# A change to a kernel

A Trainium2 kernel in raw Bass. Each change is traced through the code before it is run; then its result is given, and at the end why.

## The inputs

From the reference program:

~~~python
kernel_name = 'mk_macaron_d2_jaxref_r8_f95d7f'
~~~

The reference program's inputs, by name, type and shape:

~~~text
L0_attn_x: float32 [32, 256, 128]
L0_attn_Wq: float32 [128, 128]
L0_attn_bq: float32 [128]
L0_attn_Wd: float32 [128, 32]
L0_attn_bd: float32 [32]
L0_attn_Wu: float32 [32, 256]
L0_attn_bu: float32 [256]
L0_attn_Wo: float32 [128, 128]
L0_attn_bo: float32 [128]
L0_ffn_weight: float32 [128, 128]
L0_ffn_aux_weight1: float32 [128, 128]
L0_ffn_aux_weight2: float32 [128, 128]
L0_ffn_bias: float32 [128]
L1_attn_Q: float32 [64, 128, 16]
L1_attn_K: float32 [64, 128, 16]
L1_attn_V: float32 [64, 128, 16]
L1_attn_W: float32 [128, 64, 16]
L1_ffn_w_freq_real: float32 [128, 128]
L1_ffn_w_freq_imag: float32 [128, 128]
L1_ffn_bias: float32 [128]
~~~

## The kernel

This version passes the check below. Parts that the changes do not touch are left out, as marked.

~~~python
import concourse.bass as bass
import numpy as np
from concourse import mybir
from contextlib import ExitStack
F32 = mybir.dt.float32
F32R = mybir.dt.float32r
BF16 = mybir.dt.bfloat16
ALU = mybir.AluOpType
ACT = mybir.ActivationFunctionType
AX = mybir.AxisListType
B, T, D = 32, 256, 128
P = 128
TILES = B * T // P
BT = T // P
G = 16
GT = TILES // G
GB = B // G
GW = GT * D
H0, R = 16, 32
E0 = D // H0
H, DQ, DV = 16, 64, 64
PAIRS = H // 2
# ... lines 23 to 26 left out
OUT_SCALE = 1.0 / H
# ... lines 28 to 39 left out
def count(n):
    return n.i * n.step + n.base if isinstance(n, Count) else n
# ... lines 42 to 46 left out
    last = (G - LEAD) // 2
    before = []
# ... lines 49 to 61 left out
        before = stages
    for t in range(G - LEAD, G):
        turn(before, t)
def batches(eng, batch):
    batch(0, 0, first=True)
    batch(1, 1)
    with eng.bass.Fori(1, B // 2 - 1, engines=[eng.engine], head_slot={eng.engine: 0}) as i:
        for j in range(2):
            batch(Count(i, 2, j), j)
    batch(B - 2, 0)
    batch(B - 1, 1, last=True)
def has_batch(b):
    return isinstance(b, Count) or b < B
def above_0(n):
    return isinstance(n, Count) or n > 0
def build(nc, x, Wq, bq, Wd, bd, Wu, bu, Wo, bo, W1, W2, W3, ffn_bias, Q, K, V, W, w_re, w_im, fft_bias, dft, out):
    ctx = ExitStack()
    with ctx:
        def sb(name, shape, dt=F32):
            return ctx.enter_context(nc.sbuf_tensor(name, shape, dt))
        def sem(name):
            return ctx.enter_context(nc.semaphore(name))
        x_all = sb("x_all", [P, TILES * D])
        ident = sb("ident", [P, P])
        mask = sb("mask", [P, T])
        ones_bf = sb("ones_bf", [P, 512], BF16)
        head_mask = sb("head_mask", [P, GB, P])
        wq_s = sb("wq_s", [P, D]); wd_s = sb("wd_s", [P, R]); wu_s = sb("wu_s", [R, 2 * D])
        bd_s = sb("bd_s", [R, 1]); wo_s = sb("wo_s", [P, D])
        w123_s = sb("w123_s", [P, 3, D]); wre_s = sb("wre_s", [P, D]); wim_s = sb("wim_s", [P, D])
# ... lines 92 to 98 stand in the diff
        wt_s = sb("wt_s", [P, 3, D])
        w23 = sb("w23", [P, D]); wc = sb("wc", [P, D])
        wkv_hi = sb("wkv_hi", [P, 2 * D], F32R); wkv_lo = sb("wkv_lo", [P, 2 * D], F32R)
        wq_hi = sb("wq_hi", [P, D], F32R); wq_lo = sb("wq_lo", [P, D], F32R); bq_col = sb("bq_col", [P, 1])
        abT = sb("abT", [P, 2, D]); circ = sb("circ", [P, D])
        bias_bf = sb("bias_bf", [P, 5 * D], BF16)
        kvrow = sb("kvrow", [1, 2 * D])
# ... lines 106 to 112 stand in the diff
        neg_mean = sb("neg_mean", [P, 2, GT]); shift = sb("shift", [P, 2, GT])
        act_pause = sb("act_pause", [P, 2])
        pause = sb("pause", [P, 7])
        z_bst = sb("z_bst", [P, BT, 6]); z_mv = sb("z_mv", [P, BT, 2]); z_veps = sb("z_veps", [P, BT])
        z_rstd = sb("z_rstd", [P, BT]); z_xn = sb("z_xn", [P, BT * D]); z_xT = sb("z_xT", [P, T])
# ... lines 118 to 139 stand in the diff
        pool_const = sem("pool_const");
        su_pe = sem("su_pe"); su_ev = sem("su_ev"); su_row = sem("su_row"); bias_ready = sem("bias_ready")
        su_hi = sem("su_hi"); su_lo = sem("su_lo"); w_heads_ready = sem("w_heads_ready")
        stats_done = sem("stats_done"); mv_ready = sem("mv_ready")
        pool_step = sem("pool_step"); rstd_ready = sem("rstd_ready")
        shift_ready = sem("shift_ready"); neg_mean_ready = sem("neg_mean_ready")
        xn_ready = sem("xn_ready"); xn_act_ready = sem("xn_act_ready"); tr_done = sem("tr_done"); xT_ready = sem("xT_ready"); xllo_ready = sem("xllo_ready"); wlin_ready = sem("wlin_ready")
        mm_done = sem("mm_done"); th_ready = sem("th_ready"); x_ready = sem("x_ready")
        q_done = sem("q_done"); kv_done = sem("kv_done"); ek_ready = sem("ek_ready"); eq_ready = sem("eq_ready"); v0_ready = sem("v0_ready"); phk_ready = sem("phk_ready"); phq_ready = sem("phq_ready")
        ctx_done = sem("ctx_done"); cbd_ready = sem("cbd_ready"); nd_done = sem("nd_done")
        den_ready = sem("den_ready"); zr_ready = sem("zr_ready"); y0_ready = sem("y0_ready"); y0t_done = sem("y0t_done"); yT0_ready = sem("yT0_ready")
        qk_done = sem("qk_done"); qk_out = sem("qk_out"); qkhi_ready = sem("qkhi_ready"); qklo_ready = sem("qklo_ready")
# ... lines 152 to 158 stand in the diff
        z_rstd_ready = sem("z_rstd_ready"); z_xn_ready = sem("z_xn_ready"); z_tr_done = sem("z_tr_done")
        z_xT_ready = sem("z_xT_ready"); out_ready = sem("out_ready"); out_done = sem("out_done")
        block = ctx.enter_context(nc.Block())
        FFN_LOADS, SMALL_LOADS, BIAS_LOADS = 3, 9, 4
        X_LOADS = (0, 2, 5, G)
        def xg(g, t=0, n=GT):
            return x_all[:, bass.ds(count(g * GW + t * D), n * D)]
        def xb(b, t=0, n=BT):
            return x_all[:, bass.ds(count(b * (BT * D) + t * D), n * D)]
# ... lines 168 to 173 left out
        V_BANKS, W_BANKS = (4, 7), (0, 6)
        BANK_QK, BANK_S, BANK_X, BANK_T, BANK_Y = 0, 1, 5, 6, 7
        FIRST_V_BANKS = (BANK_X, BANK_T)
        FFN1, LIN, FFN2, SPEC1 = range(4)
        SOFT = 4 * G
        ACT_TILES = {FFN1: 2, LIN: 3, FFN2: 2, SPEC1: 2}
# ... lines 180 to 186 stand in the diff
            def tiles_of(a, b0, b1):
                return a[b0:b1].rearrange("b (t p) d -> p (b t) d", p=P)
            for k, w in enumerate((W1, W2, W3)):
                sp.dma_start(w123_s[:, k, :], w).then_inc(in_ffn, 16)
            for loaded, g0, g1 in zip(in_x, X_LOADS, X_LOADS[1:]):
# ... lines 192 to 195 left out
                sp.dma_start(x_all[:, g0 * GW:g1 * GW].rearrange("p (t d) -> p t d", d=D), tiles_of(x, g0 * GB, g1 * GB)).then_inc(loaded, 16)
# ... lines 197 to 207 left out
        def _(pool):
            nc.gpsimd.memset(ident[:], 0.0).then_inc(pool_step, 1)
# ... lines 210 to 219 left out
            nc.gpsimd.affine_select(out=mask[:], in_=mask[:], compare_op=ALU.is_ge, fill=MASKED, base=P,
                                    pattern=[[-1, T]], channel_multiplier=1).then_inc(pool_const, 1)
# ... lines 222 to 228 left out
            def inv_std(n, j, w):
# ... lines 230 to 234 left out
                if w == GT:
                    nc.gpsimd.tensor_tensor(neg_mean[:, j, :], mv[:, j, :, 0], minus_1[:], ALU.mult).then_inc(neg_mean_ready, 1)
# ... lines 237 to 239 left out
                if w == GT:
                    pool.wait_ge(rstd_ready, count(n + 1))
                    pool.wait_ge(neg_mean_ready, count(n + 1))
                    nc.gpsimd.tensor_tensor(shift[:, j, :], neg_mean[:, j, :], rstd[:, j, :], ALU.mult).then_inc(shift_ready, 1)
            def g_inv_std(phase):
                return lambda g, j: inv_std(g + phase * G, j, GT)
            phases(pool, [[(5, g_inv_std(phase))] for phase in (FFN1, LIN, FFN2, SPEC1)])
            def scale_probs(n, j, buf):
                pool.wait_ge(rinv_ready, count(n + 1))
                r = rinv[:, j, :].rearrange("p (h q) -> p h q", h=2)
                nc.gpsimd.tensor_tensor(pr[:, buf, :, 0, :], pr[:, buf, :, 0, :],
                                        r[:, :, 0:1].to_broadcast([P, 2, P]), ALU.mult)
                nc.gpsimd.tensor_tensor(pr[:, buf, :, 1:3, :].rearrange("p h b k -> p h (b k)"),
                                        pr[:, buf, :, 1:3, :].rearrange("p h b k -> p h (b k)"),
                                        r[:, :, 1:2].to_broadcast([P, 2, 2 * P]), ALU.mult).then_inc(pn_ready, 1)
            pool.wait_ge(in_vw, 32)
            nc.gpsimd.tensor_copy(w_heads.rearrange("d (h v) -> d h v", h=H),
                                  w_raw.rearrange("d (v h) -> d h v", h=H)).then_inc(w_heads_ready, 1)
            def z_inv_std(b):
                pool.wait_ge(z_mv_ready, count(b + 1))
                if above_0(b):
                    pool.wait_ge(z_xn_ready, count(BT * b))
                nc.gpsimd.tensor_tensor(z_veps[:], z_mv[:, :, 1], eps_t[:, 0:BT], ALU.add).then_inc(z_veps_ready, 1)
                pool.wait_ge(z_veps_ready, count(b + 1))
# ... lines 264 to 277 stand in the diff
            nc.vector.memset(bias_bf[:], 0.0)
            nc.vector.memset(kvrow[:], 0.0)
            steps = [0]
            def rowstep(ins):
                steps[0] += 1
                ins.then_inc(su_row, 1)
                dve.wait_ge(su_row, count(steps[0]))
            def split(cur, at, n):
                for part in range(3):
                    piece = bias_bf[32 * part:32 * part + 1, at:at + n]
                    rowstep(nc.vector.tensor_copy(piece, cur))
                    if part < 2:
                        nxt = rest[:, part, 0:n]
                        rowstep(nc.vector.tensor_copy(nxt, piece))
                        rowstep(nc.vector.tensor_tensor(nxt, cur, nxt, ALU.subtract))
                        cur = nxt
            def bias_parts():
                dve.wait_ge(in_bias, 16 * BIAS_LOADS)
                rowstep(nc.vector.tensor_scalar(rows[:, FFT_B:FFT_B + D], rows[:, FFT_B:FFT_B + D], 0.5, None, ALU.mult))
                split(rows[:, 0:3 * D], 0, 3 * D)
                nc.vector.memset(kvrow[:, 0:1], 0.0).then_inc(bias_ready, 1)
            def bias_of_keys_values():
                dve.wait_ge(su_ev, 5)
                nc.vector.tensor_tensor(wkv_lo[:], ps[:, 4, 0:2 * D], wkv_hi[:].bitcast(F32), ALU.subtract)
                nc.vector.tensor_tensor(wq_lo[:], wq_s[:], wq_hi[:].bitcast(F32), ALU.subtract).then_inc(wlin_ready, 1)
# ... lines 303 to 330 left out
            def g_stats(phase):
                def f(g, j):
                    if phase == FFN1 and isinstance(g, int) and g in X_LOADS:
                        dve.wait_ge(in_x[X_LOADS.index(g)], 16)
# ... lines 335 to 338 left out
            def add_tanh(k):
                def f(g, j):
                    dve.wait_ge(th_ready, count(g + (k * G + 1)))
                    nc.vector.scalar_tensor_tensor(out=xg(g), in0=th[:, j, :], scalar=0.5, in1=xg(g),
                                                   op0=ALU.mult, op1=ALU.add).then_inc(x_ready, 1)
# ... lines 344 to 361 left out
            def x_lin_low(g, j):
# ... lines 363 to 366 left out
                nc.vector.tensor_tensor(xl_lo[:, j, :], ps[:, 0, :], xl_hi[:, j, :].bitcast(F32), ALU.subtract).then_inc(xllo_ready, 1)
            def context_mask(g, j):
# ... lines 369 to 373 left out
                nc.vector.tensor_tensor(cbd[:, :, P:], head_mask[:].rearrange("p b (h e) -> p b h e", e=E0)[:, :, :, 0],
                                        c[:, :, P:P + 1].to_broadcast([P, GB, H0]), ALU.mult).then_inc(cbd_ready, 1)
            def z_and_y(g, j):
# ... lines 377 to 383 left out
                nc.vector.tensor_tensor(y0[:].rearrange("p t (h e) -> p t h e", e=E0),
                                        num_den[:, :, 0:P].rearrange("p t (h e) -> p t h e", e=E0),
                                        zr[:].unsqueeze(3).to_broadcast([P, GT, H0, E0]), ALU.mult).then_inc(y0_ready, 1)
# ... lines 387 to 396 left out
            def x_low(b, j):
# ... lines 398 to 400 left out
                nc.vector.tensor_tensor(x_lo[:, j, :], ps[:, BANK_X, 0:T], x_hi[:, j, :].bitcast(F32), ALU.subtract).then_inc(xlo_ready, 1)
            def qk_low(n, j):
# ... lines 403 to 405 left out
                nc.vector.tensor_tensor(qk_lo[:, j], qk_raw[:, P:] if j == 0 else ps[:, BANK_QK, P:],
                                        qk_hi[:, j].bitcast(F32), ALU.subtract).then_inc(qklo_ready, 1)
# ... lines 408 to 424 left out
            def probs_T(n, j):
                dve.wait_ge(pt_done, count(n + 1))
                if above_0(n - 1):
                    dve.wait_ge(pv_done, count(n - 1))
                nc.vector.tensor_copy(pT[:, j].rearrange("p h b q -> p (h b q)")[:, 0:512],
                                      ps[:, BANK_T, :]).then_inc(pTa_ready, 1)
            def values_copy(b, j, c):
                dve.wait_ge(v_done, count(4 * b + (c + 1)))
                if c == 0:
                    if above_0(PAIRS * (b - 1)):
                        dve.wait_ge(pv_done, count(PAIRS * (b - 1)))
                nc.vector.tensor_copy(vv[:, j, c % 2, 512 * (c // 2):512 * (c // 2) + 512], ps[:, BANK_X, :]).then_inc(v_ready, 1)
            def add_z(b, w_after=None):
                dve.wait_ge(w_done, count(b + 1 if w_after is None else w_after))
                nc.vector.tensor_tensor(xb(b), ps[:, BANK_X, 0:BT * D], xb(b), ALU.add).then_inc(x_ready, 1)
            def add_spectral(b, w_after):
                dve.wait_ge(w_done, count(w_after))
                nc.vector.tensor_tensor(xb(b), ps[:, BANK_X, BT * D:], xb(b), ALU.add).then_inc(out_ready, 1)
            def z_stats(b):
                dve.wait_ge(x_ready, count(b + (SOFT + 1)))
                nc.vector.memset(pause[:, 6:7], 0.0)
                for t in range(BT):
# ... lines 447 to 450 left out
                for t in range(BT):
                    last = nc.vector.bn_aggr(z_mv[:, t, :], z_bst[:, t, :])
                last.then_inc(z_mv_ready, 1)
            def z_norm(b, t):
# ... lines 455 to 458 left out
                nc.vector.tensor_scalar(z_xn[:, t * D:(t + 1) * D], xb(b, t, 1), z_mv[:, t, 0:1],
                                        z_rstd[:, t:t + 1], ALU.subtract, ALU.mult).then_inc(z_xn_ready, 1)
            def qk_weights_low():
                for i in range(4):
                    dve.wait_ge(su_hi, count(i + 1))
                    at = slice(512 * (i % 2), 512 * (i % 2) + 512)
                    nc.vector.scalar_tensor_tensor(out=wqk_lo[:, i // 2, at], in0=ps[:, i, :], scalar=QK_SCALES[i // 2],
                                                   in1=wqk_hi[:, i // 2, at].bitcast(F32),
                                                   op0=ALU.mult, op1=ALU.subtract).then_inc(su_lo, 1)
            def v_low():
                for i in range(2):
# ... lines 470 to 481 stand in the diff
            mask_scores(0, 0)
            mask_scores(1, 1)
            def batch(b, jb, first=False, last=False):
                for p in range(0, PAIRS, 2):
# ... lines 486 to 489 left out
                    if p == LN_TURN and has_batch(b + 2):
                        ln_soft_stats(b + 2, jb)
                    if p == Z_TURN and not first:
                        z_stats(b - 1)
                    if p == X_TURN and not last:
                        x_low(b + 1, 1 - jb)
                    if p == 0:
                        values_copy(b, jb, 2)
                    if p == V_TURN and not last:
                        values_copy(b + 1, 1 - jb, 0)
                    if not (first and p == 0):
                        probs_T(n - 1, 1)
# ... lines 502 to 504 left out
                        z_norm(b - 2, 1)
                    if p + 1 == LN_TURN + 3 and has_batch(b + 2):
# ... lines 507 to 517 stand in the diff
                        mask_scores(n + 3, 1)
            batches(dve, batch)
            z_norm(B - 2, 0)
            z_norm(B - 2, 1)
            probs_T(B * PAIRS - 1, 1)
            add_spectral(B - 2, B)
            add_z(B - 1, B + 1)
            z_stats(B - 1)
            z_norm(B - 1, 0)
            z_norm(B - 1, 1)
            add_spectral(B - 1, B + 2)
        @block.scalar
        def _(act):
# ... lines 531 to 535 left out
            nc.scalar.copy(wt_s[:, 0:2, :].rearrange("p a d -> p (a d)"), ps[:, 0, 0:2 * D]).then_inc(su_ev, 1)
            act.wait_ge(su_pe, 2)
            nc.scalar.copy(w23[:], ps[:, 2, 0:D]).then_inc(su_ev, 1)
            act.wait_ge(su_pe, 3)
            nc.scalar.copy(wc[:], ps[:, 3, 0:D]).then_inc(su_ev, 1)
            def small_out():
                act.wait_ge(su_pe, 4)
                nc.scalar.copy(wt_s[0:R, 2, :], ps[0:R, 2, 0:D])
                nc.scalar.copy(abT[:, 0, :], ps[:, 3, 0:D])
                nc.scalar.mul(abT[:, 1, :], ps[:, 3, D:2 * D], -1.0).then_inc(su_ev, 1)
                act.wait_ge(su_pe, 5)
                nc.scalar.copy(wkv_hi[:], ps[:, 4, 0:2 * D])
                nc.scalar.copy(wq_hi[:], wq_s[:])
                nc.scalar.mul(circ[:], ps[:, 2, D:2 * D], 0.5 / D).then_inc(su_ev, 1)
            def qk_weights_high():
                for i in range(4):
                    act.wait_ge(su_pe, count(6 + i))
                    nc.scalar.mul(wqk_hi[:, i // 2, 512 * (i % 2):512 * (i % 2) + 512], ps[:, i, :], QK_SCALES[i // 2]).then_inc(su_hi, 1)
            def v_high():
                for i in range(2):
                    act.wait_ge(su_pe, count(10 + i))
                    nc.scalar.copy(v_hi[:, 512 * i:512 * i + 512], ps[:, V_BANKS[i], :]).then_inc(su_hi, 1)
# ... lines 558 to 564 stand in the diff
                    act.wait_ge(shift_ready, count(n + 1))
                    if above_0(n - 1):
                        act.wait_ge(tr_done, count(n - 1))
                    nc.scalar.copy(act_pause[:, j:j + 1], shift[:, j, 0:1])
                    for t in range(GT - ACT_TILES[phase], GT):
# ... lines 570 to 573 left out
            def xT_out(phase):
                def f(g, j):
# ... lines 576 to 582 left out
                    if phase == LIN:
                        nc.scalar.copy(xl_hi[:, j, :], ps[:, 0, :]).then_inc(xT_ready, 1)
                    else:
                        nc.scalar.copy(xT[:, j, :], ps[:, j, :]).then_inc(xT_ready, 1)
# ... lines 587 to 594 left out
            def exp_k(g, j):
# ... lines 596 to 598 left out
                nc.scalar.activation(ek[:], kv[:, :, 0:P], ACT.Exp, bias=-1.0).then_inc(ek_ready, 1)
            def values_lin(g, j):
                if above_0(g):
                    act.wait_ge(ctx_done, count(g))
                nc.scalar.copy(vones[:, :, 0:P], kv[:, :, P:2 * P]).then_inc(v0_ready, 1)
            def exp_q(g, j):
# ... lines 605 to 608 left out
                nc.scalar.activation(rq[:], ps[:, LIN_Q, :], ACT.Relu, bias=bq_col[:]).then_inc(eq_ready, 1)
            def y0T_out(g, j):
                act.wait_ge(y0t_done, count(g + 1))
                act.wait_ge(mm_done, count(g + G))
                nc.scalar.copy(yT0[:], ps[:, y_turned(g), :]).then_inc(yT0_ready, 1)
# ... lines 614 to 618 left out
            def x_high(b, j):
# ... lines 620 to 622 left out
                nc.scalar.copy(x_hi[:, j, :], ps[:, BANK_X, 0:T]).then_inc(xhi_ready, 1)
            def qk_whole(n):
                act.wait_ge(qk_done, count(n + 1))
                if above_0(n - 1):
                    act.wait_ge(qklo_ready, count(n - 1))
                    act.wait_ge(s_done, count(2 * n - 2))
                nc.scalar.copy(qk_raw[:], ps[:, BANK_QK, :]).then_inc(qk_out, 1)
            def qk_high_even(n, evens):
# ... lines 631 to 633 left out
                nc.scalar.copy(qk_hi[:, 0], qk_raw[:, P:]).then_inc(qkhi_ready, 1)
            def qk_high_odd(n):
# ... lines 636 to 638 left out
                nc.scalar.copy(qk_odd[:], ps[:, BANK_QK, :].rearrange("p (s k) -> p s k", s=2)[:, :, 0:P])
                nc.scalar.copy(qk_hi[:, 1], ps[:, BANK_QK, P:]).then_inc(qkhi_ready, 1)
            def exp_head(n, j, h, buf):
# ... lines 642 to 648 left out
                for qt in range(2):
                    w = (qt + 1) * P
                    at = 2 * h + qt
                    dst = pr[:, buf, h, 0, :] if qt == 0 else pr[:, buf, h, 1:3, :].rearrange("p b k -> p (b k)")
                    last = nc.scalar.activation(dst, ps[:, BANK_S + 2 * j + h, qt * P:qt * P + w], ACT.Exp,
                                                bias=neg_max[:, j, at:at + 1], scale=-1.0, accum_out=rsum[:, j, at:at + 1])
                last.then_inc(exp_ready, 1)
            def probs_T(n, j):
                act.wait_ge(pt_done, count(n + 1))
                if above_0(n - 1):
                    act.wait_ge(pv_done, count(n - 1))
                nc.scalar.copy(pT[:, j].rearrange("p h b q -> p (h b q)")[:, 512:768], ps[:, BANK_Y, j * T:(j + 1) * T]).then_inc(pTb_ready, 1)
            def values_out(b, j, c, bank=BANK_X):
                act.wait_ge(v_done, count(4 * b + (c + 1)))
                if c == 0:
# ... lines 664 to 683 stand in the diff
                    act.wait_ge(w_done, count(b + 1 if w_after is None else w_after))
                nc.scalar.copy(z_xT[:], ps[:, BANK_X, T:2 * T]).then_inc(z_xT_ready, 1)
            qk_weights_high()
# ... lines 687 to 689 left out
            qk_whole(0)
# ... lines 691 to 694 left out
            exp_head(0, 0, 0, 0)
            exp_head(0, 0, 1, 0)
            def batch(b, jb, first=False, last=False):
# ... lines 698 to 710 stand in the diff
                        qk_high_even(n + 2, b * (PAIRS // 2) + (p // 2 + 2))
                    exp_head(n + 1, 1, 0, pr_of(p + 1))
                    if not (first and p == 0):
# ... lines 714 to 733 stand in the diff
            mm, tr = nc.tensor.matmul, nc.tensor.transpose
            wu_kv = wu_s[:].rearrange("r (h s e) -> r s h e", s=2, e=E0)
            pe.wait_ge(pool_const, 3)
            pe.wait_ge(in_ffn, 16 * FFN_LOADS)
            tr(ps[:, 0, 0:D], w123_s[:, 0, :], ident[:])
            tr(ps[:, 0, D:2 * D], w123_s[:, 1, :], ident[:]).then_inc(su_pe, 1)
            pe.wait_ge(su_ev, 1)
            mm(ps[:, 2, 0:D], wt_s[:, 1, :], w123_s[:, 2, :], start=True, stop=True).then_inc(su_pe, 1)
            pe.wait_ge(su_ev, 2)
            mm(ps[:, 3, 0:D], wt_s[:, 0, :], w23[:], start=True, stop=True).then_inc(su_pe, 1)
            pe.wait_ge(su_ev, 3)
            def small_products():
                pe.wait_ge(in_small, 16 * SMALL_LOADS)
                tr(ps[0:R, 2, 0:D], wd_s[:], ident[:])
                cos, sin, nsin = (dft_s[:, k, :] for k in range(3))
                mm(ps[:, 3, 0:D], wre_s[:], cos, start=True, stop=False, skip_group_check=True)
                mm(ps[:, 3, 0:D], wim_s[:], sin, start=False, stop=True, skip_group_check=True)
                mm(ps[:, 3, D:2 * D], wim_s[:], cos, start=True, stop=False, skip_group_check=True)
                mm(ps[:, 3, D:2 * D], wre_s[:], nsin, start=False, stop=True, skip_group_check=True).then_inc(su_pe, 1)
                pe.wait_ge(su_ev, 4)
                for s in range(2):
                    mm(ps[:, 4, s * D:(s + 1) * D], wt_s[0:R, 2, :], wu_kv[:, s], start=True, stop=True)
                for s in range(2):
                    mm(ps[0:1, 7, s * D:(s + 1) * D], bd_s[:], wu_kv[:, s], start=True, stop=True)
                mm(ps[:, 2, D:2 * D], abT[:, 0, :], cos, start=True, stop=False, skip_group_check=True)
                mm(ps[:, 2, D:2 * D], abT[:, 1, :], sin, start=False, stop=True, skip_group_check=True).then_inc(su_pe, 1)
# ... lines 760 to 773 left out
            def out_weights():
                pe.wait_ge(w_heads_ready, 1)
                pe.wait_ge(su_lo, 1)
# ... lines 777 to 805 left out
            def product(phase, w, bias, freed, before):
                def f(g, j):
# ... lines 808 to 815 left out
                    mm(bank.rearrange("p (t d) -> p t d", d=D), ones_bf[:, 0:P], bias_rows(bias, D), start=True, stop=False,
                       skip_group_check=True)
                    for t in range(GT):
                        last = mm(bank[:, t * D:(t + 1) * D], xT[:, j, t * P:(t + 1) * P], w, start=False, stop=True,
                                  skip_group_check=True)
                    last.then_inc(mm_done, 1)
                return f
            def keys_values(g, j):
# ... lines 824 to 827 left out
                if isinstance(g, int) and g == 0:
                    pe.wait_ge(su_ev, 5)
                    pe.wait_ge(wlin_ready, 1)
                    pe.wait_ge(bias_ready, 2)
                for k in range(2):
                    bank = ps[:, LIN_KV + k, :]
                    mm(bank.rearrange("p (t d) -> p t d", d=2 * D), ones_bf[:, 0:P], bias_rows(KV_B, 2 * D), start=True, stop=False,
                       skip_group_check=True)
                    for t in range(2):
                        at, o = slice((2 * k + t) * P, (2 * k + t + 1) * P), bank[:, t * 2 * D:(t + 1) * 2 * D]
# ... lines 838 to 841 left out
            def queries(g, j):
# ... lines 843 to 847 left out
                mm(o, wq_lo[:], xl_hi[:, j, :], start=False, stop=True, skip_group_check=True).then_inc(q_done, 1)
# ... lines 849 to 877 left out
            def lin_project_out(g, j):
                pe.wait_ge(yT0_ready, count(g + 1))
                pe.wait_ge(x_ready, count(g + G))
                mm(ps[:, LIN_O, :].rearrange("p (t d) -> p t d", d=D), ones_bf[:, 0:P], bias_rows(BO_B, D), start=True, stop=False,
                   skip_group_check=True)
                for t in range(GT):
                    last = mm(ps[:, LIN_O, t * D:(t + 1) * D], yT0[:, t * P:(t + 1) * P], wo_s[:], start=False, stop=True,
                              skip_group_check=True)
# ... lines 886 to 892 left out
            def x_transpose(b, j):
                pe.wait_ge(xn_ready, count(b + (SOFT + 1)))
                for t in range(BT):
                    last = tr(ps[:, BANK_X, t * P:(t + 1) * P], xn[:, j, t * D:(t + 1) * D], ident[:])
                last.then_inc(tr_done, 1)
            def qk_product(n, p, jb, j):
                of_pair = slice(p * 2 * DQ, (p + 1) * 2 * DQ)
# ... lines 900 to 905 left out
            def scores(n, jb, j):
# ... lines 907 to 913 left out
                for k, (q, key) in enumerate(((qk_hi, qk_hi), (qk_hi, qk_lo), (qk_lo, qk_hi))):
                    for h in range(2):
                        of_head = slice(h * DQ, (h + 1) * DQ)
                        last = mm(ps[:, BANK_S + 2 * j + h, P:P + T], q[of_head, j, 0:P], key[of_head, j, P:],
                                  start=(k == 0), stop=(k == 2), skip_group_check=True)
                        if k == 2:
                            last.then_inc(s_done, 1)
            def probs_transpose(n, j, buf, y_calls):
# ... lines 922 to 924 left out
                for k in range(6):
                    if k == 4 and above_0(n):
                        pe.wait_ge(pTb_ready, count(n))
                        pe.wait_ge(y_ready, count(y_calls))
                    to = ps[:, BANK_T, k * P:(k + 1) * P] if k < 4 else ps[:, BANK_Y, j * T + (k - 4) * P:j * T + (k - 3) * P]
                    last = tr(to, pr[:, buf, k // 3, k % 3, :], ident[:])
                last.then_inc(pt_done, 1)
            def values(b, j, c, bank=BANK_X):
                at = slice(512 * (c // 2), 512 * (c // 2) + 512)
                tok = slice((c % 2) * P, (c % 2 + 1) * P)
                mm(ps[:, bank, :], x_hi[:, j, tok], v_hi[:, at], start=True, stop=False, skip_group_check=True)
                mm(ps[:, bank, :], x_hi[:, j, tok], v_lo[:, at], start=False, stop=False, skip_group_check=True)
                mm(ps[:, bank, :], x_lo[:, j, tok], v_hi[:, at], start=False, stop=True, skip_group_check=True).then_inc(v_done, 1)
            def products(n, p, jb, j, half):
                pe.wait_ge(pTa_ready, count(n + 1))
                pe.wait_ge(pTb_ready, count(n + 1))
                for kt in range(BT):
                    for k in range(2):
                        h = 2 * p + k
                        last = mm(ps[k * DV:(k + 1) * DV, BANK_Y, half * T + kt * P:(half + 1) * T], vv[:, jb, kt, h * DV:(h + 1) * DV],
# ... lines 945 to 957 stand in the diff
                for t in range(BT):
                    last = tr(ps[:, BANK_X, T + t * P:T + (t + 1) * P], z_xn[:, t * D:(t + 1) * D], ident[:])
                last.then_inc(z_tr_done, 1)
            def spectral_product(b):
                o = ps[:, BANK_X, BT * D:]
                mm(o.rearrange("p (t d) -> p t d", d=D), ones_bf[:, 0:P],
                   bias_bf[:, FFT_B:FFT_B + D].unsqueeze(1).to_broadcast([P, BT, D]), start=True, stop=False, skip_group_check=True)
                for t in range(BT):
                    last = mm(o[:, t * D:(t + 1) * D], z_xT[:, t * P:(t + 1) * P], circ[:], start=False, stop=True,
                              skip_group_check=True)
                last.then_inc(w_done, 1)
            qk_weights()
            pe.wait_ge(x_ready, 4 * G)
            x_transpose(0, 0)
            v_weights()
# ... lines 973 to 983 stand in the diff
            scores(0, 0, 0)
            scores(1, 0, 1)
# ... lines 986 to 997 stand in the diff
                        else:
                            pe.wait_ge(qk_out, count(b * (PAIRS // 2) + (p // 2 + 2)))
                        qk_product(n + 2, (p + 2) % PAIRS, jb if p + 2 < PAIRS else 1 - jb, j)
# ... lines 1001 to 1015 stand in the diff
                            pe.wait_ge(x_ready, count(b + SOFT))
                        if above_0(b - 1):
                            pe.wait_ge(out_ready, count(b - 1))
                    if p > V_TURN and not last:
                        pe.wait_ge(v_ready, count(4 * (b + 1) + (p - V_TURN)))
                    if p >= V_TURN and not last:
# ... lines 1022 to 1027 stand in the diff
                            scores(n + 2, jb if p + 2 < PAIRS else 1 - jb, 1)
                        pe.wait_ge(pTb_ready, count(n))
                        if p > 1:
                            products(n - 2, p - 2, jb, 1, 0)
                        elif not first:
                            products(n - 2, PAIRS - 1, 1 - jb, 1, 0)
                        products(n - 1, p - 1, jb, 0, 1)
            batches(pe, batch)
            pe.wait_ge(out_ready, B - 2)
            spectral_transpose(B - 2)
            probs_transpose(B * PAIRS - 1, 1, pr_of(PAIRS - 1), B * PAIRS // 2)
            pe.wait_ge(z_xT_ready, B - 1)
# ... lines 1040 to 1046 stand in the diff
_INS = ["L0_attn_x", "L0_attn_Wq", "L0_attn_bq", "L0_attn_Wd", "L0_attn_bd", "L0_attn_Wu", "L0_attn_bu",
        "L0_attn_Wo", "L0_attn_bo", "L0_ffn_weight", "L0_ffn_aux_weight1", "L0_ffn_aux_weight2", "L0_ffn_bias",
        "L1_attn_Q", "L1_attn_K", "L1_attn_V", "L1_attn_W", "L1_ffn_w_freq_real", "L1_ffn_w_freq_imag", "L1_ffn_bias"]
# ... lines 1050 to 1052 left out
def kernel(**inputs):
# ... lines 1054 to 1063 left out
    args.append(nc.dram_tensor("out", (B, T, D), F32, kind="ExternalOutput").ap())
# ... lines 1065 to 1067 left out
~~~

## The check

Each version is built for the chip and then run in the instruction-level simulator with its race detector on. The run must end, and the outputs must be finite and agree with the reference within bounds. A version can fail by a data race, a semaphore race, a deadlock, NaN or inf, wrong values, a read of memory that it has not written, or a refusal by the build. The simulator fills memory that was never written with NaN and refuses most reads of bytes that still belong to an earlier tile.

## Change 1, to the kernel above

~~~diff
--- before.py
+++ after.py
@@ -92,7 +92,7 @@
         dft_s = sb("dft_s", [P, 3, D])
         rows = sb("rows", [1, 5 * D])
         FFN_B, FFT_B, BO_B, KV_B = 0, D, 2 * D, 3 * D
-        space = sb("space", [P, 2 * BT * H * DV + 2 * PAIRS * T])
+        space = sb("space", [P, 3 * D * H + 2 * DV * H])
         q_raw, k_raw, v_raw = (space[0:DQ, k * D * H:(k + 1) * D * H] for k in range(3))
         w_raw = space[:, 3 * D * H:3 * D * H + DV * H]
         w_heads = space[:, 3 * D * H + DV * H:3 * D * H + 2 * DV * H]
@@ -106,7 +106,9 @@
         rest = sb("rest", [1, 2, 3 * D])
         wqk_hi = sb("wqk_hi", [P, 2, H * DQ], F32R); wqk_lo = sb("wqk_lo", [P, 2, H * DQ], F32R)
         v_hi = sb("v_hi", [P, H * DV], F32R); v_lo = sb("v_lo", [P, H * DV], F32R)
-        wz = sb("wz", [P, PAIRS, D])
+        wz_hi = sb("wz_hi", [P, PAIRS, D], F32R);
+        y_hi = sb("y_hi", [P, 2 * PAIRS * T], F32R); y_lo = sb("y_lo", [P, 2 * PAIRS * T], F32R)
+        oT = sb("oT", [P, T])
         half_neg = sb("half_neg", [P, GT]); eps_t = sb("eps_t", [P, GT])
         bst = sb("bst", [P, 2, GT, 6]); mv = sb("mv", [P, 2, GT, 2])
         veps = sb("veps", [P, 2, GT]); rstd = sb("rstd", [P, 2, GT]); minus_1 = sb("minus_1", [P, GT])
@@ -118,22 +120,25 @@
         xn = sb("xn", [P, 2, GW])
         xT = sb("xT", [P, 2, GW])
         th = sb("th", [P, 2, GW])
-        xl_hi = sb("xl_hi", [P, 2, GW], F32R); xl_lo = sb("xl_lo", [P, 2, GW], F32R)
-        eq = sb("eq", [P, GW]); rq = sb("rq", [P, GW]); ek = sb("ek", [P, GT, P])
-        phq = sb("phq", [P, 2, GW]); phk = sb("phk", [P, GT, P])
+        xl_hi = y_hi[:, 0:2 * GW].rearrange("p (i n) -> p i n", i=2)
+        xl_lo = sb("xl_lo", [P, 2, GW], F32R)
+        pr = sb("pr", [P, 3, 2, 3, P])
+        eq = pr[:, 0].rearrange("p e k q -> p (e k q)")[:, 0:GW]; rq = pr[:, 1].rearrange("p e k q -> p (e k q)")[:, 0:GW]
+        phk = pr[:, 2].rearrange("p e k q -> p (e k) q")[:, 0:GT, :]
+        phq = sb("phq", [P, 2, GW])
+        pT = sb("pT", [P, 2, 2, 3, P])
+        ek, y0, yT0 = (pT.rearrange("p i e k q -> p (i e k) q")[:, GT * i:GT * (i + 1), :] for i in range(3))
+        yT0 = yT0.rearrange("p t n -> p (t n)")
         vones = sb("vones", [P, GT, P + 1])
         cbd = sb("cbd", [P, GB, P + H0])
         den = sb("den", [P, GT, H0]); zr = sb("zr", [P, GT, H0])
-        y0 = sb("y0", [P, GT, P]); yT0 = sb("yT0", [P, GW])
+        wz_lo = xl_lo.rearrange("p i (h d) -> p (i h) d", d=D)
+        y_raw = phq
         x_hi = sb("x_hi", [P, 2, T], F32R); x_lo = sb("x_lo", [P, 2, T], F32R)
         qk_raw = sb("qk_raw", [P, 2 * T]); qk_odd = sb("qk_odd", [P, 2, P])
         qk_hi = sb("qk_hi", [P, 2, P + T], F32R); qk_lo = sb("qk_lo", [P, 2, P + T], F32R)
         neg_max = sb("neg_max", [P, 2, 4]); rsum = sb("rsum", [P, 2, 4]); rinv = sb("rinv", [P, 2, 4])
-        pr = sb("pr", [P, 3, 2, 3, P])
-        pT = sb("pT", [P, 2, 2, 3, P])
         vv = space[:, 0:2 * BT * H * DV].rearrange("p (r t n) -> p r t n", r=2, t=BT)
-        y_ring = space[:, 2 * BT * H * DV:]
-        yT = y_ring.rearrange("p (r a t) -> p r a t", r=2, a=PAIRS)
         ps = ctx.enter_context(nc.psum_tensor("ps", [P, 8, 512], F32))
         in_x = [sem(f"in_x{k}") for k in range(3)]; in_ffn = sem("in_ffn")
         in_small = sem("in_small"); in_bias = sem("in_bias"); in_qk = sem("in_qk"); in_vw = sem("in_vw")
@@ -152,7 +157,7 @@
         s_done = sem("s_done"); max_ready = sem("max_ready"); exp_ready = sem("exp_ready")
         rinv_ready = sem("rinv_ready"); pn_ready = sem("pn_ready"); pt_done = sem("pt_done")
         pTa_ready = sem("pTa_ready"); pTb_ready = sem("pTb_ready")
-        pv_done = sem("pv_done"); y_ready = sem("y_ready")
+        pv_done = sem("pv_done"); y_ready = sem("y_ready"); yhi_ready = sem("yhi_ready"); ylo_ready = sem("ylo_ready"); o_done = sem("o_done"); o_ready = sem("o_ready")
         v_done = sem("v_done"); v_ready = sem("v_ready"); w_done = sem("w_done")
         xhi_ready = sem("xhi_ready"); xlo_ready = sem("xlo_ready")
         z_stats_done = sem("z_stats_done"); z_mv_ready = sem("z_mv_ready"); z_veps_ready = sem("z_veps_ready")
@@ -180,7 +185,12 @@
         X_TURN, LN_TURN, W_TURN, V_TURN, Z_TURN = 2, 4, 3, 6, 6
         def pr_of(p):
             return 0 if p % 2 == 0 else 1 + p % PAIRS // 2 % 2
-        W_STEPS = ((0, 6), (6, 12), (12, 16))
+        W_PAIRS = ((0, 3), (3, 6), (6, 8))
+        def y_places(jb, p):
+            at = jb * PAIRS + p - 1
+            if at > 0:
+                return [(slice((at - 1) * T, (at + 1) * T), slice(0, 2 * T))]
+            return [(slice((2 * PAIRS - 1) * T, 2 * PAIRS * T), slice(0, T)), (slice(0, T), slice(T, 2 * T))]
         QK_SCALES = (SCORE_SCALE, 1.0)
         @block.sync
         def _(sp):
@@ -264,14 +274,32 @@
                 nc.gpsimd.tensor_tensor(z_rstd[:], z_veps[:], half_neg[:, 0:BT], ALU.pow).then_inc(z_rstd_ready, 1)
             inv_std(SOFT, 0, BT)
             inv_std(SOFT + 1, 1, BT)
+            def y_low(b, jb, p, calls):
+                pool.wait_ge(yhi_ready, count(calls))
+                if p == 1 and above_0(b - 1):
+                    pool.wait_ge(o_done, count(b - 1))
+                for to, at in y_places(jb, p):
+                    last = nc.gpsimd.tensor_tensor(y_lo[:, to], y_raw[:, (p + 1) // 2 % 2, at], y_hi[:, to].bitcast(F32), ALU.subtract)
+                last.then_inc(ylo_ready, 1)
             def batch(b, jb, first=False, last=False):
                 for p in range(PAIRS):
                     scale_probs(b * PAIRS + p, p % 2, pr_of(p))
+                    if p == 0 and not first:
+                        y_low(b - 1, 1 - jb, PAIRS - 3, b * (PAIRS // 2) - 1)
+                    if p == 2 and not first:
+                        y_low(b - 1, 1 - jb, PAIRS - 1, b * (PAIRS // 2))
+                    if p == 4 or p == 6:
+                        y_low(b, jb, p - 3, b * (PAIRS // 2) + (p // 2 - 1))
                     if p == LN_TURN and has_batch(b + 2):
                         inv_std(b + (SOFT + 2), jb, BT)
                     if p == Z_TURN and not first:
                         z_inv_std(b - 1)
             batches(pool, batch)
+            y_low(B - 1, 1, PAIRS - 3, B * (PAIRS // 2) - 1)
+            y_low(B - 1, 1, PAIRS - 1, B * (PAIRS // 2))
+            pool.wait_ge(yhi_ready, B * (PAIRS // 2) + 1)
+            nc.gpsimd.tensor_tensor(y_lo[:, (2 * PAIRS - 1) * T:], y_raw[:, 1, 0:T], y_hi[:, (2 * PAIRS - 1) * T:].bitcast(F32),
+                                    ALU.subtract).then_inc(ylo_ready, 1)
             z_inv_std(B - 1)
         @block.vector
         def _(dve):
@@ -470,12 +498,19 @@
                     dve.wait_ge(su_hi, count(4 + i + 1))
                     nc.vector.tensor_tensor(v_lo[:, 512 * i:512 * i + 512], ps[:, V_BANKS[i], :],
                                             v_hi[:, 512 * i:512 * i + 512].bitcast(F32), ALU.subtract).then_inc(su_lo, 1)
+            def w_low():
+                for i in range(2):
+                    dve.wait_ge(su_hi, count(6 + i + 1))
+                    nc.vector.scalar_tensor_tensor(out=wz_lo[:, 4 * i:4 * i + 4, :].rearrange("p h d -> p (h d)"), in0=ps[:, W_BANKS[i], :],
+                                                   scalar=OUT_SCALE, in1=wz_hi[:, 4 * i:4 * i + 4, :].rearrange("p h d -> p (h d)").bitcast(F32),
+                                                   op0=ALU.mult, op1=ALU.subtract).then_inc(su_lo, 1)
             ln_soft_stats(0, 0)
             ln_soft_norm(0, 0)
             ln_soft_stats(1, 1)
             qk_weights_low()
             x_low(0, 0)
             v_low()
+            w_low()
             ln_soft_norm(1, 1)
             qk_low(0, 0)
             qk_low(1, 1)
@@ -507,11 +542,11 @@
                         ln_soft_norm(b + 2, jb)
                     if not (last and p == PAIRS - 2):
                         qk_low(n + 3, 1)
+                    probs_T(n, 0)
                     if p + 1 == W_TURN + 2 and not first:
                         add_z(b - 1)
                         if above_0(b - 1):
                             add_spectral(b - 2, b)
-                    probs_T(n, 0)
                     inv_sum(n + 1, 1)
                     if not (last and p == PAIRS - 2):
                         mask_scores(n + 2, 0)
@@ -558,7 +593,7 @@
             def w_out():
                 for i in range(2):
                     act.wait_ge(su_pe, count(12 + i))
-                    nc.scalar.mul(wz[:, 4 * i:4 * i + 4, :].rearrange("p h d -> p (h d)"), ps[:, W_BANKS[i], :], OUT_SCALE).then_inc(su_ev, 1)
+                    nc.scalar.mul(wz_hi[:, 4 * i:4 * i + 4, :].rearrange("p h d -> p (h d)"), ps[:, W_BANKS[i], :], OUT_SCALE).then_inc(su_hi, 1)
             def act_norm(phase):
                 def f(g, j):
                     n = g + phase * G
@@ -664,20 +699,31 @@
                     if above_0(PAIRS * (b - 1)):
                         act.wait_ge(pv_done, count(PAIRS * (b - 1)))
                 nc.scalar.copy(vv[:, j, c % 2, 512 * (c // 2):512 * (c // 2) + 512], ps[:, bank, :]).then_inc(v_ready, 1)
-            def y_out(b, jb, p, first=False):
+            def y_out(b, p, calls):
                 act.wait_ge(pv_done, count(b * PAIRS + p))
+                if above_0(calls - 2):
+                    act.wait_ge(ylo_ready, count(calls - 2))
+                nc.scalar.copy(y_raw[:, (p + 1) // 2 % 2, :], ps[:, BANK_Y, :]).then_inc(y_ready, 1)
+            def y_high(b, jb, p, calls, first=False):
+                act.wait_ge(y_ready, count(calls))
                 if p == 1 and above_0(b - 1):
-                    act.wait_ge(w_done, count(b - 1))
-                at = jb * PAIRS + p - 1
-                if at > 0:
-                    nc.scalar.copy(y_ring[:, (at - 1) * T:(at + 1) * T], ps[:, BANK_Y, :]).then_inc(y_ready, 1)
-                else:
-                    if not first:
-                        nc.scalar.copy(yT[:, 1, PAIRS - 1, :], ps[:, BANK_Y, 0:T])
-                    nc.scalar.copy(yT[:, 0, 0, :], ps[:, BANK_Y, T:2 * T]).then_inc(y_ready, 1)
+                    act.wait_ge(o_done, count(b - 1))
+                places = y_places(jb, p)
+                if first and p == 1:
+                    places = places[1:]
+                    nc.scalar.copy(y_hi[:, (2 * PAIRS - 1) * T:], y_raw[:, 1, 0:T])
+                for to, at in places:
+                    last = nc.scalar.copy(y_hi[:, to], y_raw[:, (p + 1) // 2 % 2, at])
+                last.then_inc(yhi_ready, 1)
             def last_y_out():
                 act.wait_ge(pv_done, B * PAIRS)
-                nc.scalar.copy(yT[:, 1, PAIRS - 1, :], ps[:, BANK_Y, 0:T]).then_inc(y_ready, 1)
+                act.wait_ge(ylo_ready, B * (PAIRS // 2) - 1)
+                nc.scalar.copy(y_raw[:, 1, 0:T], ps[:, BANK_Y, 0:T]).then_inc(y_ready, 1)
+                act.wait_ge(y_ready, B * (PAIRS // 2) + 1)
+                nc.scalar.copy(y_hi[:, (2 * PAIRS - 1) * T:], y_raw[:, 1, 0:T]).then_inc(yhi_ready, 1)
+            def o_out(b):
+                act.wait_ge(o_done, count(b + 1))
+                nc.scalar.copy(oT[:], ps[:, BANK_X, 0:T]).then_inc(o_ready, 1)
             def z_xT_out(b, w_after=None):
                 act.wait_ge(z_tr_done, count(b + 1))
                 if above_0(b):
@@ -698,13 +744,13 @@
                 for p in range(0, PAIRS, 2):
                     n = b * PAIRS + p
                     if p > 0:
-                        y_out(b, jb, p - 1, first)
+                        y_out(b, p - 1, b * (PAIRS // 2) + p // 2)
                     elif not first:
-                        y_out(b - 1, 1 - jb, PAIRS - 1)
+                        y_out(b - 1, PAIRS - 1, b * (PAIRS // 2))
+                    if not (last and p == PAIRS - 2):
+                        qk_whole(n + 2)
                     if p == X_TURN and not last:
                         x_high(b + 1, 1 - jb)
-                    if not (last and p == PAIRS - 2):
-                        qk_whole(n + 2)
                     if p == X_TURN and above_0(b - 1):
                         z_xT_out(b - 2)
                     if not (last and p == PAIRS - 2):
@@ -714,20 +760,28 @@
                         probs_T(n - 1, 1)
                     if not (last and p == PAIRS - 2):
                         qk_high_odd(n + 3)
+                    if p + 1 == W_TURN + 2 and not first:
+                        o_out(b - 1)
                     exp_head(n + 1, 1, 1, pr_of(p + 1))
                     if p == 0:
                         values_out(b, jb, 3)
                     if p == V_TURN and not last:
                         values_out(b + 1, 1 - jb, 1)
                     probs_T(n, 0)
+                    if p > 0:
+                        y_high(b, jb, p - 1, b * (PAIRS // 2) + p // 2, first)
+                    elif not first:
+                        y_high(b - 1, 1 - jb, PAIRS - 1, b * (PAIRS // 2))
                     if not (last and p == PAIRS - 2):
                         exp_head(n + 2, 0, 0, 0)
                         exp_head(n + 2, 0, 1, 0)
             batches(act, batch)
-            y_out(B - 1, 1, PAIRS - 1)
+            y_out(B - 1, PAIRS - 1, B * (PAIRS // 2))
+            y_high(B - 1, 1, PAIRS - 1, B * (PAIRS // 2))
             z_xT_out(B - 2)
             probs_T(B * PAIRS - 1, 1)
             last_y_out()
+            o_out(B - 1)
             z_xT_out(B - 1, B + 1)
         @block.tensor
         def _(pe):
@@ -945,13 +999,22 @@
                                   pT[:, j, k, 0:2, :] if kt == 0 else pT[:, j, k, 2, :], start=(kt == 0), stop=(kt == 1),
                                   skip_group_check=True)
                 last.then_inc(pv_done, 1)
-            def project_out(b, j, steps, only=False):
-                pe.wait_ge(y_ready, count(PAIRS // 2 * (b + 1) + 1))
-                for k in range(*steps):
-                    t, p = k // PAIRS, k % PAIRS
-                    last = mm(ps[:, BANK_X, t * D:(t + 1) * D], yT[:, j, p, t * P:(t + 1) * P], wz[:, p, :],
-                              start=(p == 0), stop=(p == PAIRS - 1), skip_group_check=True)
-                if (only or not above_0(b)) and steps[1] == BT * PAIRS:
+            def project_out(b, j, pairs):
+                calls = PAIRS // 2 * (b + 1)
+                for p in range(*pairs):
+                    if p in (0, 3, 5, 7):
+                        pe.wait_ge(ylo_ready, count(calls + (-2, -1, 0, 1)[(0, 3, 5, 7).index(p)]))
+                    of_pair = slice((j * PAIRS + p) * T, (j * PAIRS + p + 1) * T)
+                    mm(ps[:, BANK_X, 0:T], wz_hi[:, p, :], y_hi[:, of_pair], start=(p == 0), stop=False, skip_group_check=True)
+                    mm(ps[:, BANK_X, 0:T], wz_hi[:, p, :], y_lo[:, of_pair], start=False, stop=False, skip_group_check=True)
+                    last = mm(ps[:, BANK_X, 0:T], wz_lo[:, p, :], y_hi[:, of_pair], start=False, stop=(p == PAIRS - 1), skip_group_check=True)
+                if pairs[1] == PAIRS:
+                    last.then_inc(o_done, 1)
+            def out_transpose(b, only=False):
+                pe.wait_ge(o_ready, count(b + 1))
+                for t in range(BT):
+                    last = tr(ps[:, BANK_X, t * D:(t + 1) * D], oT[:, t * P:(t + 1) * P], ident[:])
+                if only or not above_0(b):
                     last.then_inc(w_done, 1)
             def spectral_transpose(b):
                 pe.wait_ge(z_xn_ready, count(BT * b + BT))
@@ -973,11 +1036,10 @@
             out_weights()
             pe.wait_ge(su_lo, 4)
             pe.wait_ge(xlo_ready, 1)
-            pe.wait_ge(su_ev, 6)
+            pe.wait_ge(su_lo, 7)
             qk_product(0, 0, 0, 0)
-            pe.wait_ge(su_lo, 6)
             values(0, 0, 0)
-            pe.wait_ge(su_ev, 7)
+            pe.wait_ge(su_lo, 8)
             values(0, 0, 1, FIRST_V_BANKS[1])
             pe.wait_ge(qk_out, 1)
             qk_product(1, 1, 0, 1)
@@ -986,12 +1048,6 @@
             def batch(b, jb, first=False, last=False):
                 for p in range(PAIRS):
                     n, j = b * PAIRS + p, p % 2
-                    if p == X_TURN:
-                        pe.wait_ge(v_ready, count(4 * (b + 1)))
-                        if above_0(b - 1):
-                            spectral_transpose(b - 2)
-                        if not last:
-                            x_transpose(b + 1, 1 - jb)
                     if not (last and p >= PAIRS - 2):
                         if p % 2 == 0:
                             pe.wait_ge(qklo_ready, count(n + 2))
@@ -1001,15 +1057,19 @@
                     if p < 2:
                         pe.wait_ge(v_ready, count(4 * b + (p + 2)))
                         values(b, jb, p + 2)
+                    if p == X_TURN:
+                        pe.wait_ge(v_ready, count(4 * (b + 1)))
+                        if above_0(b - 1):
+                            spectral_transpose(b - 2)
+                        if not last:
+                            x_transpose(b + 1, 1 - jb)
                     if p == W_TURN and not first:
                         if not last:
                             pe.wait_ge(xlo_ready, count(b + 2))
                         if above_0(b - 1):
                             pe.wait_ge(z_xT_ready, count(b - 1))
-                    if W_TURN <= p < W_TURN + len(W_STEPS) and not first:
-                        project_out(b - 1, 1 - jb, W_STEPS[p - W_TURN])
-                    if p == W_TURN + len(W_STEPS) - 1 and above_0(b - 1):
-                        spectral_product(b - 2)
+                    if W_TURN <= p < W_TURN + len(W_PAIRS) and not first:
+                        project_out(b - 1, 1 - jb, W_PAIRS[p - W_TURN])
                     if p == V_TURN and not last:
                         pe.wait_ge(xlo_ready, count(b + 2))
                         if not first:
@@ -1022,6 +1082,10 @@
                         values(b + 1, 1 - jb, p - V_TURN)
                     if not (first and p == 0):
                         probs_transpose(n - 1, 1 - j, pr_of(p - 1), b * (PAIRS // 2) + p // 2)
+                    if p == W_TURN + len(W_PAIRS) - 1 and not first:
+                        out_transpose(b - 1)
+                        if above_0(b - 1):
+                            spectral_product(b - 2)
                     if p % 2 == 1:
                         if not (last and p == PAIRS - 1):
                             scores(n + 1, jb if p + 1 < PAIRS else 1 - jb, 0)
@@ -1040,7 +1104,8 @@
             spectral_product(B - 2)
             products(B * PAIRS - 1, PAIRS - 1, 1, 1, 0)
             pe.wait_ge(out_ready, B - 1)
-            project_out(B - 1, 1, (0, BT * PAIRS), only=True)
+            project_out(B - 1, 1, (0, PAIRS))
+            out_transpose(B - 1, only=True)
             spectral_transpose(B - 1)
             pe.wait_ge(z_xT_ready, B)
             spectral_product(B - 1)
~~~

### Trace

1. Hunks in order.
- `space` gets a new size expression. `wz` becomes `wz_hi` (F32R), and `y_hi`, `y_lo` and `oT` are added.
- `xl_hi` becomes a view of `y_hi`. `eq`, `rq`, `phk` become views of `pr`, and `ek`, `y0`, `yT0` views of `pT`. `wz_lo` is a view of `xl_lo`, `y_raw` is `phq`, and `y_ring`/`yT` go.
- New semaphores are `yhi_ready`, `ylo_ready`, `o_done`, `o_ready`. `W_PAIRS` and `y_places` are new.
- Pool gains `y_low` and tail calls.
- DVE gains `w_low`, and `probs_T(n, 0)` moves before `add_z`.
- ACT: `w_out` increments `su_hi`. `y_out` is split into `y_out` and `y_high`, `o_out` is new, and `x_high` moves after `qk_whole`.
- PE: `project_out` produces the transposed result, `out_transpose` is new, the startup waits change, and the X_TURN block moves.

2. Space. `space` was 4096+4096 = 8192 floats; now it is 6144+2048 = 8192, unchanged. The large tensors are: x_all 32768, space 32768, wqk 16384, v 8192, wz_hi 4096, y_hi+y_lo 32768, oT 1024, xn/xT/th 12288, xl_lo 4096, phq 4096, pr 9216, pT 6144, x_hi/lo 4096, qk_raw/odd/hi/lo 9216, z_xn/z_xT 2048, vones/cbd/den/zr 3728. Those come to 182928 bytes. Constants and setup tensors (ident through rest) add about 25024 bytes, and small statistics about 640. The total is near 208600, perhaps 209200 with padding, against about 208 KiB (the Trainium skill's SBUF page, after the descriptor scratch). It fits by about 3,600 bytes.

3. View shapes. `pT` has 2*2*3 = 12 blocks of 128; three slices of GT = 4 cover 0..12 disjointly. `pr[:, 0]` gives 768 columns, of which 512 are used; `phk` takes 4 of 6 blocks. `xl_hi` takes 1024 of 4096 columns. `wz_lo` merges i=2 and h=4 into 8 blocks, contiguous. `pT.rearrange` and `xl_lo.rearrange` act on the handle, not on `[:]`. Whether the handle has that method is not printed.

4. Alias lifetimes. Does a softmax write meet a linear-phase reader? Apart from `qk_weights()`, PE issues no softmax work before `pe.wait_ge(x_ready, 4 * G)`. `exp_head(0, ...)` depends on masked scores, which depend on PE `scores(0, 0, 0)`. pT is written after `pt_done`, y_raw and y_hi after `pv_done`. `w_low` writes over `xl_lo` after `su_hi` 7, from `w_out`, from `su_pe` 12, issued by PE after the phases. All are ordered.

5. Startup. `su_hi`: 4 + 2 + 2 = 8. `su_lo`: 4 + 2 + 2 = 8. `qk_product(0)` overwrites bank 0 = `W_BANKS[0]`; `pe.wait_ge(su_lo, 7)` follows both the ACT and the DVE read. `values(0,0,0)` needs v_lo (6), which is covered. `values(0, 0, 1, FIRST_V_BANKS[1])` uses bank 6 after `su_lo` 8. DVE `w_low` needs only ACT and out_weights; the visible waits there are `w_heads_ready` 1 and `su_lo` 1. No cycle shows. `su_ev` loses 6 and 7, and both printed waits on them are gone. Lines 777 to 805 are left out.

6. Ring contents. Call p=1 in batch b carries pair 7 of b-1 and pair 0; p=3 carries 1,2; p=5 carries 3,4; p=7 carries 5,6. Their call numbers are 4b+1 to 4b+4. For the projection of b-1, calls=4b: pair 0 waits 4b-2 (pairs 0..2 present), pair 3 waits 4b-1, pair 5 waits 4b, pair 7 waits 4b+1. Each matches.

7. Unwritten data in batch 0. `y_out(0, 1, 1)` copies all of BANK_Y, although products wrote only half 1. `probs_transpose(0, 0, ...)` has written columns 0:256 of that bank, so half 0 is written and finite. `y_high` fills the last y_hi slot from `y_raw[:, 1, 0:T]` before Pool reads it through `y_places(0, 1)`. Batch 1's pair 7 overwrites that slot later.

8. y_raw reuse. Slots by p=1,3,5,7 are 1,0,1,0. `y_out` with `calls` waits `ylo_ready` at calls-2, the previous user of that slot; that Pool increment also follows `yhi_ready`. The tail writes slot 1 after 127, whose p=5 used slot 1. Ordered.

9. y_hi/y_lo reuse. At p=1 both wait `o_done` b-1, meaning batch b-2's projection has finished. Slot 7 of the other half was last read for b-3. Ordered.

10. Can turn 4 or 5 deadlock? ACT at p=4 runs y_out (pv 8b+3, from PE p=3; ylo 4b from Pool p=2), then qk_whole(8b+6), probs_T(8b+3) (PE p=4), qk_high_odd(8b+7) (PE p=5's first product), then `o_out(b - 1)`. PE p=5 then projects pairs 6,7, waiting `ylo_ready` 4b+1. Pool reaches that at p=4 after `scale_probs(8b+4)`, whose exponentials ACT finished at p=2. Call 4b+1's `y_high` also ran at p=2. Pool advances, `o_done` rises and ACT copies. PE's probs_transpose(8b+4) needs `pTb_ready` 8b+4, given by ACT before o_out. Then out_transpose waits `o_ready`. DVE now takes probs_T(8b+4) before `add_z`, matching PE's order. No cycle.

11. BANK_X. At p=2 the transposes wait `v_ready` 4(b+1). At W_TURN, PE waits `xlo_ready` b+2 and `z_xT_ready` b-1, so both readers have finished. Between turns 3 and 5 no other matmul targets bank 5, so the accumulation group opened by `start=(p == 0)` is not broken. ACT reads 0:T after `o_done`; `out_transpose` overwrites after `o_ready`; spectral_product follows. Values at p=6 wait for `x_ready` and `out_ready`. The moved X_TURN block pairs with the moved `x_high`, and qk_product(n+2) needs only DVE's earlier qk_low(n+1).

12. Algebra. `wz_hi^T @ y` gives [d, tokens]; oT holds that; the transpose restores [tokens, d] at `t * D`. The three terms hi·hi, hi·lo, lo·hi suffice for precision.

13. `w_done`. out_transpose(0) gives 1, spectral_product(k) gives k+2; spectral(30) gives 32, the final out_transpose 33, spectral(31) 34. These match `add_z(B - 1, B + 1)` and `B + 2`. Tail ylo reaches 129 after `last_y_out`, and pair 7 waits 129. oT is rewritten only after the next `o_done`, behind PE's reads.

14. Operands. Pool `y_low` touches only SBUF. The new F32R matmuls have F32R on both sides with N=256 in one bank. Whether a Pool output as F32R is accepted, the Trainium skill does not say.

15. Weighing. No fault followed. The riskiest new access is PE reading `y_lo` for pair 7, closed by `pe.wait_ge(ylo_ready, ...)` at calls+1. The remaining doubt lies with builder acceptance (handle `rearrange`, Pool F32R) and the left-out lines. The forecast is a pass.

Verdict before the run: it passes the check (chance of passing: 77 in 100).

### Result

The version passed the check. It also gave the right result on a Trainium2 chip.

## Why change 1 passed

A near version failed with a data race:

~~~text
RaceCondition: Single-core race (core 0)
READ(phq) without proper synchronization with prior op WRITE(phq) which is Activation instruction #2626, but this READ is only synchronized with Activation instructions through #2624.
Prior Instruction I-5409 : ACT TensorCopy wait:S[ylo_ready]>=126 out=[dt.float32@phq_set:[[1024, 128], [1, 512]]] in=[dt.float32@ps_set+3584:[[4096, 128], [1, 512]]]  update:S[y_ready]++1
Current Instruction I-5410 : ACT TensorCopy out=[dt.float32r@y_hi_set+3328:[[4096, 128], [1, 512]]] in=[dt.float32@phq_set:[[1024, 128], [1, 512]]]  update:S[yhi_ready]++1
~~~

From that version to this one:

~~~diff
--- before.py
+++ after.py
@@ -705,5 +705,6 @@
                     act.wait_ge(ylo_ready, count(calls - 2))
                 nc.scalar.copy(y_raw[:, (p + 1) // 2 % 2, :], ps[:, BANK_Y, :]).then_inc(y_ready, 1)
-            def y_high(b, jb, p, first=False):
+            def y_high(b, jb, p, calls, first=False):
+                act.wait_ge(y_ready, count(calls))
                 if p == 1 and above_0(b - 1):
                     act.wait_ge(o_done, count(b - 1))
@@ -719,4 +720,5 @@
                 act.wait_ge(ylo_ready, B * (PAIRS // 2) - 1)
                 nc.scalar.copy(y_raw[:, 1, 0:T], ps[:, BANK_Y, 0:T]).then_inc(y_ready, 1)
+                act.wait_ge(y_ready, B * (PAIRS // 2) + 1)
                 nc.scalar.copy(y_hi[:, (2 * PAIRS - 1) * T:], y_raw[:, 1, 0:T]).then_inc(yhi_ready, 1)
             def o_out(b):
@@ -768,7 +770,7 @@
                     probs_T(n, 0)
                     if p > 0:
-                        y_high(b, jb, p - 1, first)
+                        y_high(b, jb, p - 1, b * (PAIRS // 2) + p // 2, first)
                     elif not first:
-                        y_high(b - 1, 1 - jb, PAIRS - 1)
+                        y_high(b - 1, 1 - jb, PAIRS - 1, b * (PAIRS // 2))
                     if not (last and p == PAIRS - 2):
                         exp_head(n + 2, 0, 0, 0)
@@ -776,5 +778,5 @@
             batches(act, batch)
             y_out(B - 1, PAIRS - 1, B * (PAIRS // 2))
-            y_high(B - 1, 1, PAIRS - 1)
+            y_high(B - 1, 1, PAIRS - 1, B * (PAIRS // 2))
             z_xT_out(B - 2)
             probs_T(B * PAIRS - 1, 1)
~~~

The easiest break is inside ACT. `y_out` writes `y_raw` from `BANK_Y`, and `y_high` reads it back on the same queue. `act.wait_ge(y_ready, count(calls))` holds that read until the copy's own increment. In the loop, ACT's `probs_T(n, 0)` stands between the two and waits on `pt_done`, which PE gives after its own wait on the same `y_ready` count. In the tail nothing stands between them, so only the direct wait orders the read.

The near version's message is that tail pair. `wait:S[ylo_ready]>=126` is call 128, 128 - 2. The `y_hi` offset 3328 is 13 * 256, which is `y_places(1, 7)` with `at` = 14. The source is `phq`, slot 0, since (7 + 1) // 2 % 2 = 0. Its `y_high` had no wait on `y_ready`, so the read was synchronized only through #2624, and the write is #2626. The differing lines add the wait in `y_high` and pass `calls`. `last_y_out` gets its own wait at B * (PAIRS // 2) + 1 = 129.

The deciding rule, from the message: queue order on ACT does not order a read behind the preceding write; a semaphore wait does. The Trainium skill's VectorE page supports it: a ScalarE accumulator output used as the next op's `scale` was measured stale. For this plain copy the near version on a chip is not run. This version passed there.

The trace in hindsight. The forecast was right, but the trace missed the deciding access. Step 8 closes only slot reuse through `ylo_ready` at calls-2, and step 15 names PE's read of `y_lo` as riskiest. No step quotes the `y_ready` wait in `y_high` or in `last_y_out`. Recounted, the call numbers, slots, `w_done` 33 and 34, `ylo_ready` 129 and the turn 4 and 5 order in steps 6 to 13 hold.

The result settles the doubts in steps 3 and 14: `rearrange` on the handle, and a Pool output in F32R. Step 2's total is an estimate, and the build fitted. Steps 5 and 15 leaned on left-out lines.

To carry over. When a change stages data in a buffer that one ScalarE copy writes and a later ScalarE copy reads, check for a wait that covers the first copy, directly or through another engine's wait on it, or an explicit drain, at every call site, the tail included, as well as the reuse waits.
